# A change to a kernel

A Trainium2 kernel in Tile for eight cores. Each change is traced through the code before it is run; then its result is given, and at the end why.

## The inputs

From the reference program:

~~~python
kernel_name = 'mk_audio_tower_d1_tok_aud1d512_r4_1fe26c'
~~~

The reference program's inputs, by name, type and shape, before any split over the cores:

~~~text
x: bfloat16 [64, 5000]
L0_tok_weight: bfloat16 [16, 5000, 128]
L0_tok_bias: bfloat16 [16, 128]
L0_tok_mask: bfloat16 [5000, 128]
L0_attn_gamma: bfloat16 [128]
L0_attn_w_qkv: bfloat16 [128, 1536]
L0_attn_b_qkv: bfloat16 [1536]
L0_attn_w_a: bfloat16 [128, 512]
L0_attn_b_a: bfloat16 [512]
L0_attn_w_out: bfloat16 [512, 128]
L0_attn_b_out: bfloat16 [128]
L0_ffn_Ws: bfloat16 [128, 8]
L0_ffn_bs: bfloat16 [8]
L0_ffn_W1: bfloat16 [8, 128, 512]
L0_ffn_b1: bfloat16 [8, 512]
L0_ffn_W2: bfloat16 [8, 512, 128]
L0_ffn_b2: bfloat16 [8, 128]
~~~

## The kernel

This version passes the check below.

~~~python
import concourse.bass as bass
import concourse.tile as tile
from concourse import mybir
from concourse.masks import make_identity
BF = mybir.dt.bfloat16
F32 = mybir.dt.float32
U32 = mybir.dt.uint32
ALU = mybir.AluOpType
ACTF = mybir.ActivationFunctionType
PSUM = bass.MemoryType.PSUM
NOSYNC = mybir.DependencyClass.NoSync
ALL = [list(range(8))]
G8 = ("core_a", "core_b", "hbm")
CH = 5
NQ = 125
QA = 112
E = 16
B = 64
T = 128
GROUPS = (2, 2, 3, 3, 2, 1, 1, 1, 1)
BANKS = ((0, 8), (8, 14), (14, 16))
def input_shard_spec():
    return {
        "x": (None, G8),
        "L0_tok_weight": (None, G8, None),
        "L0_tok_mask": (G8, None),
    }
def after(tc, dma, inst, why, cls=mybir.DependencyClass.Sync):
    tc.add_manual_dep(dma.ins, inst.ins.name,
                      mybir.DependencyInfo(cls, mybir.DependencyReason.DATA), reason=why)
def kernel(tc, ins, outs):
    nc = tc.nc
    x, W, mask = ins["x"], ins["L0_tok_weight"], ins["L0_tok_mask"]
    out = outs[0]
    W1, W2 = ins["L0_ffn_W1"], ins["L0_ffn_W2"]
    flat = "p a b -> p (a b)"
    with tc.sbuf_pool(name="sb", bufs=1) as sb, tc.tile_pool(name="ps", bufs=1, space=PSUM) as ps:
        wz = sb.tile([128, 512], BF, name="wz")
        nc.vector.memset(wz[:], 0.0)
        nwarm = [0]
        def keep_warm(n, tag):
            if n:
                nwarm[0] += 1
                wp = ps.tile([128, 512], F32, name=f"wp{nwarm[0]}", tag=tag)
                for _ in range(n):
                    nc.tensor.matmul(wp[:], wz[:, :128], wz[:], start=True, stop=True)
        with tc.manual_schedule(engines={mybir.EngineType.PE, mybir.EngineType.DVE, mybir.EngineType.Activation, mybir.EngineType.SP}):
            wv = W[:, :, :].rearrange("e (q c) p -> q e (c p)", c=CH)
            mview = mask[:, :].rearrange("(q c) p -> q (c p)", c=CH)
            wt = sb.tile([128, E, CH * 128], BF, name="wt")
            mk = sb.tile([128, CH * 128], BF, name="mk")
            xs = sb.tile([B, NQ * CH], BF, name="xs")
            nc.scalar.dma_start(out=xs[:], in_=x[:, :])
            nc.sync.dma_start(out=mk[:QA], in_=mview[:QA])
            nc.scalar.dma_start(out=mk[QA:NQ], in_=mview[QA:])
            nc.sync.dma_start(out=wt[:QA, 0:2], in_=wv[:QA, 0:2])
            nc.scalar.dma_start(out=wt[QA:NQ, 0:4], in_=wv[QA:, 0:4])
            nc.sync.dma_start(out=wt[:QA, 2:4], in_=wv[:QA, 2:4])
            nc.scalar.dma_start(out=wt[QA:NQ, 4:], in_=wv[QA:, 4:])
            nc.scalar.preload_act_table_set("natural_log_exp_and_others")
            e0 = 0
            for n in GROUPS:
                if e0 >= 4:
                    nc.sync.dma_start(out=wt[:QA, e0:e0 + n], in_=wv[:QA, e0:e0 + n])
                e0 += n
            wa = sb.tile([128, 512], BF, name="wa")
            nc.sync.dma_start(out=wa[:], in_=ins["L0_attn_w_a"][:, :])
            wqkv = sb.tile([128, 1536], BF, name="wqkv")
            nc.sync.dma_start(out=wqkv[:], in_=ins["L0_attn_w_qkv"][:, :])
            ident = sb.tile([128, 128], BF, name="ident")
            make_identity(nc, ident[:])
            ones = sb.tile([1, 128], BF, name="ones")
            nc.vector.memset(ones[:], 1.0)
            sel = sb.tile([E, 8, E], BF, name="sel")
            nc.gpsimd.tensor_copy(out=sel[:], in_=ident[:E, :E].unsqueeze(1).to_broadcast([E, 8, E]))
            cen = sb.tile([128, 128], BF, name="cen")
            cen_i = nc.gpsimd.tensor_scalar(out=cen[:], in0=ident[:], scalar1=-1.0 / 128.0, scalar2=None, op0=ALU.add)
            tb = sb.tile([E, 128], BF, name="tb")
            after(tc, nc.gpsimd.dma_start(out=tb[:], in_=ins["L0_tok_bias"][:, :]), cen_i, 'issue order', NOSYNC)
            rows = sb.tile([1, 1536 + 512 + 128 + 8 + 128], BF, name="rows")
            off = {}
            o = 0
            for nm, n in (("L0_attn_b_qkv", 1536), ("L0_attn_b_a", 512), ("L0_attn_b_out", 128),
                          ("L0_ffn_bs", 8), ("L0_attn_gamma", 128)):
                after(tc, nc.gpsimd.dma_start(out=rows[:, o:o + n], in_=ins[nm][:].unsqueeze(0)), cen_i, 'issue order', NOSYNC)
                off[nm] = o
                o += n
            def row(nm, a, n):
                return rows[:, off[nm] + a:off[nm] + a + n]
            wsr = sb.tile([128, 8], BF, name="wsr")
            after(tc, nc.gpsimd.dma_start(out=wsr[:], in_=ins["L0_ffn_Ws"][:, :]), cen_i, 'issue order', NOSYNC)
            b1 = sb.tile([128, 512], BF, name="b1")
            nc.vector.memset(b1[:], 0.0)
            after(tc, nc.gpsimd.dma_start(out=b1[:8], in_=ins["L0_ffn_b1"][:, :]), cen_i, 'issue order', NOSYNC)
            b2 = sb.tile([128, 128], BF, name="b2")
            nc.vector.memset(b2[:], 0.0)
            after(tc, nc.gpsimd.dma_start(out=b2[:8], in_=ins["L0_ffn_b2"][:, :]), cen_i, 'issue order', NOSYNC)
            avg = sb.tile([128, 128], BF, name="avg")
            nc.vector.memset(avg[:], 1.0 / 128.0)
            tiny = sb.tile([128, 1], F32, name="tiny")
            nc.vector.memset(tiny[:], 1e-36)
            epsb = sb.tile([128, 1], F32, name="epsb")
            nc.vector.memset(epsb[:], 1e-5)
            tri = sb.tile([128, 8, 16], BF, name="tri")
            nc.vector.memset(tri[:], 1.0)
            nc.gpsimd.affine_select(out=tri[:], in_=tri[:], compare_op=ALU.is_ge, fill=0.0, base=0,
                                    pattern=[[16, 8], [1, 16]], channel_multiplier=-1)
            nc.gpsimd.affine_select(out=tri[:], in_=tri[:], compare_op=ALU.is_ge, fill=0.0, base=0,
                                    pattern=[[-16, 8], [0, 16]], channel_multiplier=1)
            cm = sb.tile([128, 64], BF, name="cm")
            trif = tri[:].rearrange(flat)
            for g in range(2):
                nc.gpsimd.tensor_copy(out=cm[g * 64:(g + 1) * 64], in_=trif[g * 64:(g + 1) * 64, g * 64:(g + 1) * 64])
            ohT = sb.tile([128, 128], BF, name="ohT")
            nc.vector.memset(ohT[:], 0.0)
            ohk = sb.tile([128, 2, 128], BF, name="ohk")
            nc.vector.memset(ohk[:], 0.0)
            io8 = sb.tile([128, 8], F32, name="io8")
            nc.gpsimd.iota(io8[:], pattern=[[1, 8]], base=0, channel_multiplier=0,
                           allow_small_or_imprecise_dtypes=True)
            onesq = sb.tile([128, 128], BF, name="onesq")
            nc.vector.memset(onesq[:], 1.0)
            pk = sb.tile([8, 2], F32, name="pk")
            nc.gpsimd.tensor_tensor(out=pk[:], in0=ident[:8, 0:2], in1=ident[:8, 2:4], op=ALU.add)
            nc.gpsimd.tensor_tensor(out=pk[:], in0=pk[:], in1=ident[:8, 4:6], op=ALU.add)
            nc.gpsimd.tensor_tensor(out=pk[:], in0=pk[:], in1=ident[:8, 6:8], op=ALU.add)
            dia = sb.tile([128, 8, 128], BF, name="dia")
            for e in range(8):
                nc.scalar.activation(out=dia[:, e], in_=ident[:], func=ACTF.Copy, scale=float(e + 1), bias=-1.0)
            keep_warm(5, "b7")
            xtp = ps.tile([128, CH, B], BF, name="xtp", tag="b0")
            xv = xs[:].rearrange("b (q c) -> b c q", c=CH)
            for c in range(CH):
                nc.tensor.transpose(xtp[:NQ, c], xv[:, c], ident[:B, :B])
            xt = sb.tile([128, CH, B], BF, name="xt")
            nc.vector.tensor_copy(out=xt[:NQ], in_=xtp[:NQ])
            keep_warm(5, "b7")
            hp = [ps.tile([128, b - a, B], F32, name=f"hp{i}", tag=t)
                  for i, ((a, b), t) in enumerate(zip(BANKS, ("b1", "b2", "b3")))]
            mine = sb.tile([128, B, E], BF, name="mine")
            recv = sb.tile([128, 8 * T], BF, name="recv")
            e0 = 0
            bk = 0
            for gi, n in enumerate(GROUPS):
                wm = sb.tile([128, n, CH * 128], BF, name=f"wm{gi}")
                nc.vector.tensor_tensor(out=wm[:NQ], in0=wt[:NQ, e0:e0 + n],
                                        in1=mk[:NQ].unsqueeze(1).to_broadcast([NQ, n, CH * 128]), op=ALU.mult)
                for k in range(n):
                    e = e0 + k
                    a, b = BANKS[bk]
                    for c in range(CH):
                        nc.tensor.matmul(hp[bk][:, e - a], wm[:NQ, k, c * 128:(c + 1) * 128], xt[:NQ, c],
                                         start=(e == a and c == 0), stop=(e == b - 1 and c == CH - 1),
                                         skip_group_check=True)
                    if e == b - 1:
                        dst = mine[:, :, a:b].rearrange("p b e -> p e b")
                        if bk < 2:
                            nc.scalar.copy(out=dst, in_=hp[bk][:])
                        else:
                            nc.vector.tensor_copy(out=dst, in_=hp[bk][:])
                        bk += 1
                e0 += n
                keep_warm((1, 2, 2, 1, 0, 0, 0, 0, 0)[gi], "b7")
            with tc.collective(replica_groups=ALL, shared_outs=[recv[:]], sems=1) as cc:
                (rs,) = cc.sems
                inc = cc.remote_dma_broadcast_einops(recv[:], mine[:].rearrange("p b e -> p (b e)"), remote_sem=rs,
                                                     rearrange="R p (S t) -> S p (R t)")
                cc.wait_inc(rs, inc, acquire=[recv[:]])
            bt = sb.tile([128, 128], BF, name="bt")
            btp = ps.tile([128, 128], F32, name="btp", tag="b5")
            nc.tensor.matmul(btp[:], tb[:], sel[:].rearrange("k a b -> k (a b)"), start=True, stop=True)
            nc.scalar.copy(out=bt[:], in_=btp[:])
            gp = ps.tile([128, 17], F32, name="gp", tag="b0")
            nc.tensor.matmul(gp[:, 0:1], row("L0_attn_gamma", 0, 128), ones[:, :1], start=True, stop=False,
                             skip_group_check=True)
            nc.tensor.matmul(gp[:, 1:9], ones[:], row("L0_ffn_bs", 0, 8), start=False, stop=False, skip_group_check=True)
            nc.tensor.matmul(gp[:, 9:17], cen[:], wsr[:], start=False, stop=True, skip_group_check=True)
            gps = sb.tile([128, 17], F32, name="gps")
            nc.scalar.copy(out=gps[:], in_=gp[:, 0:17])
            gam = gps[:, 0:1]
            bsb = gps[:, 1:9]
            wsc = gps[:, 9:17]
            qp = ps.tile([128, 4, 128], F32, name="qp", tag="b3")
            kp = ps.tile([128, 4, 128], F32, name="kp", tag="b4")
            vp = ps.tile([128, 512], F32, name="vp", tag="b6")
            az = ps.tile([128, 512], F32, name="az", tag="b1")
            nc.tensor.matmul(vp[:], ones[:], row("L0_attn_b_qkv", 1024, 512), start=True, stop=False)
            for c in range(4):
                nc.tensor.matmul(kp[:, c], row("L0_attn_b_qkv", 512 + c * 128, 128), ones[:], start=(c == 0), stop=False,
                                 skip_group_check=True)
            nc.tensor.matmul(az[:], ones[:], row("L0_attn_b_a", 0, 512), start=True, stop=False, skip_group_check=True)
            for c in range(4):
                nc.tensor.matmul(qp[:, c], row("L0_attn_b_qkv", c * 128, 128), ones[:], start=(c == 0), stop=False,
                                 skip_group_check=True)
            h = ps.tile([128, 128], F32, name="h", tag="b7")
            hT = ps.tile([128, 128], F32, name="hT", tag="b0")
            nc.tensor.matmul(h[:], ones[:], row("L0_attn_b_out", 0, 128), start=True, stop=False, skip_group_check=True)
            nc.tensor.matmul(hT[:], row("L0_attn_b_out", 0, 128), ones[:], start=True, stop=False, skip_group_check=True)
            keep_warm(3, "b2")
            blocks = [bt[:]] + [recv[:, r * T:(r + 1) * T] for r in range(8)]
            hv = ps.tile([128, 2, 128], F32, name="hv", tag="b5")
            hc, var = hv[:, 0], hv[:, 1]
            def residual(bs):
                for i in bs:
                    nc.tensor.matmul(h[:], blocks[i], ident[:], start=False, stop=False, skip_group_check=True)
                    nc.tensor.matmul(hT[:], ident[:], blocks[i], start=False, stop=False, skip_group_check=True)
            for i, blk in enumerate(blocks):
                red = nc.tensor.matmul(hc, cen[:], blk, start=(i == 0), stop=(i == 8))
            sq = sb.tile([128, 128], BF, name="sq")
            nc.scalar.activation(out=sq[:], in_=hc, func=ACTF.Square)
            gh = sb.tile([128, 128], F32, name="gh")
            nc.vector.tensor_scalar(out=gh[:], in0=hc, scalar1=gam, scalar2=None, op0=ALU.mult)
            residual(range(0, 2))
            nc.tensor.matmul(var, avg[:], sq[:], start=True, stop=True)
            lv = sb.tile([128, 128], F32, name="lv")
            nc.scalar.activation(out=lv[:], in_=var, func=ACTF.Ln, bias=tiny[:])
            sbc = sb.tile([128, 128], F32, name="sbc")
            nc.scalar.activation(out=sbc[:], in_=lv[:], func=ACTF.Exp, scale=-0.5)
            xT = sb.tile([128, 128], BF, name="xT")
            nc.vector.scalar_tensor_tensor(out=xT[:], in0=sbc[:], scalar=(1e-5 * 1e-24 / 128.0) ** -0.5, in1=gh[:],
                                           op0=ALU.min, op1=ALU.mult)
            residual(range(2, 9))
            wo = sb.tile([128, 4, 128], BF, name="wo")
            after(tc, nc.sync.dma_start(out=wo[:], in_=ins["L0_attn_w_out"][:, :].rearrange("(c p) d -> p c d", p=128)),
                  red, "behind the exchange")
            w1 = sb.tile([128, 8, 512], BF, name="w1")
            w2 = sb.tile([128, 8, 4, 128], BF, name="w2")
            w1v = W1[:, :, :].rearrange("e d f -> d e f")
            w2v = W2[:, :, :].rearrange("e (p c) d -> p e c d", c=4)
            for i in range(2):
                after(tc, nc.sync.dma_start(out=w1[:, i * 4:(i + 1) * 4], in_=w1v[:, i * 4:(i + 1) * 4]),
                      red, "behind the exchange")
            for i in range(2):
                after(tc, nc.sync.dma_start(out=w2[:, i * 4:(i + 1) * 4], in_=w2v[:, i * 4:(i + 1) * 4]),
                      red, "behind the exchange")
            for i in range(2):
                f = slice(i * 256, (i + 1) * 256)
                nc.tensor.matmul(az[:, f], xT[:], wa[:, f], start=False, stop=True, skip_group_check=True)
            for c in range(4):
                nc.tensor.matmul(kp[:, c], wqkv[:, 512 + c * 128:512 + (c + 1) * 128], xT[:], start=False, stop=(c == 3),
                                 skip_group_check=True)
            for c in range(4):
                nc.tensor.matmul(qp[:, c], wqkv[:, c * 128:(c + 1) * 128], xT[:], start=False, stop=(c == 3),
                                 skip_group_check=True)
            u = sb.tile([128, 512], BF, name="u")
            uc = sb.tile([128, 512], BF, name="uc")
            la = sb.tile([128, 512], BF, name="la")
            L = [ps.tile([128, 2, 128], F32, name=f"L{i}", tag=("b2", "b5")[i]) for i in range(2)]
            qb = sb.tile([128, 4, 128], BF, name="qb")
            ac = sb.tile([128, 4, 128], BF, name="ac")
            ai = sb.tile([128, 4, 128], F32, name="ai")
            qs = sb.tile([128, 4, 128], BF, name="qs")
            ks = sb.tile([128, 4, 128], BF, name="ks")
            vs = sb.tile([128, 512], BF, name="vs")
            for i in range(2):
                f = slice(i * 256, (i + 1) * 256)
                nc.scalar.activation(out=u[:, f], in_=az[:, f], func=ACTF.Exp, scale=-1.0)
                nc.vector.tensor_scalar(out=uc[:, f], in0=u[:, f], scalar1=1e10 - 1.0, scalar2=None, op0=ALU.min)
            for i in range(2):
                f = slice(i * 256, (i + 1) * 256)
                nc.scalar.activation(out=la[:, f], in_=uc[:, f], func=ACTF.Ln, bias=1.0)
                for c in (2 * i, 2 * i + 1):
                    nc.tensor.matmul(L[i][:, c % 2], la[:, c * 128:(c + 1) * 128], trif, start=(c % 2 == 0),
                                     stop=(c % 2 == 1), skip_group_check=True)
            nc.vector.tensor_scalar(out=qb[:], in0=qp[:], scalar1=0.125, scalar2=None, op0=ALU.mult)
            nc.tensor.matmul(vp[:], xT[:], wqkv[:, 1024:1536], start=False, stop=True)
            for i in range(2):
                s = slice(2 * i, 2 * i + 2)
                nc.scalar.activation(out=ai[:, s], in_=L[i][:], func=ACTF.Exp)
                nc.vector.scalar_tensor_tensor(out=ks[:, s], in0=ai[:, s], scalar=1e8, in1=kp[:, s],
                                               op0=ALU.min, op1=ALU.mult)
                nc.scalar.activation(out=ac[:, s], in_=L[i][:], func=ACTF.Exp, scale=-1.0)
                nc.vector.tensor_tensor(out=qs[:, s], in0=qb[:, s], in1=ac[:, s], op=ALU.mult)
            nc.scalar.copy(out=vs[:], in_=vp[:])
            cmv = cm[:].unsqueeze(1).to_broadcast([128, 2, 64])
            keep_warm(2, "b5")
            sc_ = [ps.tile([128, 4, 64], F32, name=f"s{par}", tag=("b1", "b2")[par]) for par in range(2)]
            at = [sb.tile([128, 4, 64], BF, name=f"at{par}") for par in range(2)]
            for i in range(2):
                cc_ = slice(2 * i, 2 * i + 2)
                for c in (2 * i, 2 * i + 1):
                    for par in range(2):
                        lo = par * 64
                        for g in range(2):
                            tk = slice(g * 64, (g + 1) * 64)
                            nc.tensor.matmul(sc_[par][tk, c], ks[lo:lo + 64, c, tk], qs[lo:lo + 64, c, tk],
                                             start=True, stop=True)
                for par in range(2):
                    nc.vector.tensor_tensor(out=at[par][:, cc_], in0=sc_[par][:, cc_], in1=cmv, op=ALU.mult)
            keep_warm(1, "b6")
            os_ = sb.tile([128, 4, 128], BF, name="os_")
            for g in range(2):
                tk = slice(g * 64, (g + 1) * 64)
                op_ = ps.tile([128, 4, 64], F32, name=f"op{g}", tag=f"b{3 + g}")
                for c in range(4):
                    for par in range(2):
                        hd = 2 * c + par
                        nc.tensor.matmul(op_[par * 64:(par + 1) * 64, c], vs[tk, hd * 64:(hd + 1) * 64], at[par][tk, c],
                                         start=True, stop=True)
                if g == 0:
                    nc.scalar.copy(out=os_[:, :, tk], in_=op_[:])
                else:
                    nc.vector.tensor_copy(out=os_[:, :, tk], in_=op_[:])
            keep_warm(1, "b6")
            for c in range(4):
                nc.tensor.matmul(h[:], os_[:, c], wo[:, c], start=False, stop=(c == 3), skip_group_check=True)
            for c in range(4):
                nc.tensor.matmul(hT[:], wo[:, c], os_[:, c], start=False, stop=(c == 3), skip_group_check=True)
            st2 = sb.tile([128, 6], F32, name="st2")
            mv2 = sb.tile([128, 2], F32, name="mv2")
            nc.vector.bn_stats(out=st2[:], in_=h[:])
            nc.vector.bn_aggr(out=mv2[:], in_=st2[:])
            ln2 = sb.tile([128, 1], F32, name="ln2")
            rs2 = sb.tile([128, 1], F32, name="rs2")
            hh = sb.tile([128, 128], F32, name="hh")
            nc.scalar.copy(out=hh[:], in_=hT[:])
            nc.scalar.activation(out=ln2[:], in_=mv2[:, 1:2], func=ACTF.Ln, bias=epsb[:])
            nc.scalar.activation(out=rs2[:], in_=ln2[:], func=ACTF.Exp, scale=-0.5)
            rl = ps.tile([128, 8], F32, name="rl", tag="b5")
            nc.tensor.matmul(rl[:], hh[:], wsc, start=True, stop=True)
            lgs = sb.tile([128, 8], F32, name="lgs")
            nc.vector.scalar_tensor_tensor(out=lgs[:], in0=rl[:], scalar=rs2[:], in1=bsb, op0=ALU.mult, op1=ALU.add)
            m8 = sb.tile([128, 8], F32, name="m8")
            nc.vector.max(out=m8[:], in_=lgs[:])
            i8 = sb.tile([128, 8], U32, name="i8")
            nc.vector.max_index(out=i8[:], in_max=m8[:], in_values=lgs[:])
            idf = sb.tile([128, 1], F32, name="idf")
            nc.vector.tensor_copy(out=idf[:], in_=i8[:, 0:1])
            nmr = sb.tile([128, 1], F32, name="nmr")
            nc.gpsimd.tensor_scalar(out=nmr[:], in0=mv2[:, 0:1], scalar1=rs2[:], scalar2=-1.0, op0=ALU.mult, op1=ALU.mult)
            x2 = sb.tile([128, 128], BF, name="x2")
            nc.scalar.activation(out=x2[:], in_=h[:], func=ACTF.Identity, scale=rs2[:], bias=nmr[:])
            nc.scalar.preload_act_table(ACTF.Gelu)
            keep_warm(4, "b6")
            D = sb.tile([128, 8, 128], BF, name="D")
            xm = sb.tile([128, 8, 128], BF, name="xm")
            xmps = []
            for i in range(4):
                ee = slice(i * 2, (i + 1) * 2)
                nc.vector.tensor_scalar(out=D[:, ee], in0=dia[:, ee], scalar1=idf[:], scalar2=None, op0=ALU.is_equal)
                xmp = ps.tile([128, 256], F32, name=f"xmp{i}", tag=f"b{1 + i}")
                nc.tensor.matmul(xmp[:], x2[:], D[:, ee].rearrange(flat), start=True, stop=True)
                xmps.append(xmp)
            ohb = sb.tile([128, 8], BF, name="ohb")
            nc.gpsimd.tensor_scalar(out=ohb[:], in0=io8[:], scalar1=idf[:], scalar2=None, op0=ALU.is_equal)
            ohp = ps.tile([8, 128], BF, name="ohp", tag="b4")
            for i in (0, 1, 3, 2):
                ee = slice(i * 2, (i + 1) * 2)
                if i % 2 == 0:
                    nc.vector.tensor_copy(out=xm[:, ee].rearrange(flat), in_=xmps[i][:])
                else:
                    nc.scalar.copy(out=xm[:, ee].rearrange(flat), in_=xmps[i][:])
            zs = [ps.tile([128, 128], F32, name=f"z{c}", tag=f"b{(6, 0, 1, 2)[c]}") for c in range(4)]
            gts = []
            def up(c, es):
                for e in es:
                    nc.tensor.matmul(zs[c][:], w1[:, e, bass.ds(c, 128, step=4)], xm[:, e], start=(e == 0), stop=(e == 7),
                                     skip_group_check=True)
            for c in range(4):
                up(c, (0, 1))
            Dq = sb.tile([128, 4, 128], BF, name="Dq")
            Dp = D[:].rearrange("p (q k) t -> p k q t", k=2)
            nc.vector.tensor_tensor(out=Dq[:], in0=Dp[:, 0], in1=Dp[:, 1], op=ALU.add)
            obp = ps.tile([128, 4, 128], F32, name="obp", tag="b5")
            nc.tensor.transpose(ohp[:], ohb[:], ident[:])
            nc.vector.tensor_copy(out=ohT[:8], in_=ohp[:])
            for k in range(2):
                nc.vector.tensor_scalar(out=ohk[:8, k], in0=ohT[:8], scalar1=pk[:, k:k + 1], scalar2=None, op0=ALU.mult)
            for c in range(4):
                up(c, (2, 3))
            nc.tensor.matmul(obp[:], onesq[:], Dq[:].rearrange(flat), start=True, stop=True)
            obc = sb.tile([128, 4, 128], BF, name="obc")
            nc.scalar.copy(out=obc[:], in_=obp[:])
            for c in range(4):
                nc.tensor.matmul(zs[c][:], b1[:, bass.ds(c, 128, step=4)], ohT[:], start=False, stop=False,
                                 skip_group_check=True)
            y = ps.tile([128, 256], F32, name="y", tag="b3")
            for k in range(2):
                nc.tensor.matmul(y[:, k * 128:(k + 1) * 128], ohk[:, k], b2[:], start=(k == 0), stop=False,
                                 skip_group_check=True)
            sh = sb.tile([128, 8], F32, name="sh")
            nc.vector.tensor_scalar(out=sh[:], in0=lgs[:], scalar1=m8[:, 0:1], scalar2=None, op0=ALU.subtract)
            th = sb.tile([128, 8], F32, name="th")
            nc.scalar.activation(out=th[:], in_=sh[:], func=ACTF.Tanh, scale=0.5)
            den = sb.tile([128, 8], F32, name="den")
            nc.vector.tensor_scalar(out=den[:], in0=th[:], scalar1=-1.0, scalar2=1.0, op0=ALU.mult, op1=ALU.add)
            rden = sb.tile([128, 8], F32, name="rden")
            nc.vector.reciprocal(out=rden[:], in_=den[:])
            ex = sb.tile([128, 8], F32, name="ex")
            nc.vector.scalar_tensor_tensor(out=ex[:], in0=th[:], scalar=1.0, in1=rden[:], op0=ALU.add, op1=ALU.mult)
            ssum = sb.tile([128, 1], F32, name="ssum")
            nc.vector.tensor_reduce(out=ssum[:], in_=ex[:], axis=mybir.AxisListType.X, op=ALU.add)
            pm = sb.tile([128, 1], F32, name="pm")
            nc.vector.reciprocal(out=pm[:], in_=ssum[:])
            h2s = sb.tile([128, 128], F32, name="h2s")
            nc.scalar.copy(out=h2s[:], in_=h[:])
            pp = sb.tile([128, 2], F32, name="pp")
            ohv = ohb[:].rearrange("p (q k) -> p k q", k=2)
            nc.vector.tensor_reduce(out=pp[:], in_=ohv, axis=mybir.AxisListType.X, op=ALU.add)
            nc.vector.tensor_scalar(out=pp[:], in0=pp[:], scalar1=pm[:], scalar2=None, op0=ALU.mult)
            for c in range(4):
                up(c, range(4, 8))
                gt_ = sb.tile([128, 128], BF, name=f"g{c}")
                nc.scalar.activation(out=gt_[:], in_=zs[c][:], func=ACTF.Gelu)
                gm = sb.tile([128, 4, 128], BF, name=f"gm{c}")
                nc.vector.tensor_tensor(out=gm[:], in0=obc[:], in1=gt_[:].unsqueeze(1).to_broadcast([128, 4, 128]),
                                        op=ALU.mult)
                gts.append(gm)
            for c in range(4):
                for q in range(4):
                    nc.tensor.matmul(y[:], gts[c][:, q], w2[:, 2 * q:2 * q + 2, c], start=False, stop=(c == 3 and q == 3),
                                     skip_group_check=True)
            ya = sb.tile([128, 128], F32, name="ya")
            nc.vector.scalar_tensor_tensor(out=ya[:], in0=y[:, 0:128], scalar=pp[:, 0:1], in1=h2s[:], op0=ALU.mult, op1=ALU.add)
            fin = sb.tile([128, 128], BF, name="fin")
            nc.vector.scalar_tensor_tensor(out=fin[:], in0=y[:, 128:256], scalar=pp[:, 1:2], in1=ya[:], op0=ALU.mult, op1=ALU.add)
            allr = sb.tile([128, 8 * 128], BF, name="allr")
            with tc.collective(replica_groups=ALL, shared_outs=[allr[:]], sems=1) as cc:
                (rs,) = cc.sems
                inc = cc.remote_dma_broadcast_einops(allr[:], fin[:], remote_sem=rs,
                                                     repeat="R (a b) p -> S (R a) (b p)", sizes={"b": 8})
                cc.wait_inc(rs, inc, acquire=[allr[:]])
            nc.sync.dma_start(out=out[:, :, :].rearrange("b e p -> (b e p)").rearrange("(q f) -> q f", q=128), in_=allr[:])
~~~

## The check

Each version is built for the chip and then run in the instruction-level simulator with its race detector on. The run must end, and the outputs must be finite and agree with the reference within bounds. A version can fail by a data race, a semaphore race, a deadlock, NaN or inf, wrong values, a read of memory that it has not written, or a refusal by the build. The simulator fills memory that was never written with NaN and refuses most reads of bytes that still belong to an earlier tile. Tile gives a tile its slot at its first write; tiles of one tag take their slots in the order in which the code first writes them, while other ready work may be reordered; a deadlock over slots is found when the kernel is built. The race detector takes semaphore waits and drains, with what follows from them, as order. Queue order serves between TensorE's matmuls and transposes, except in the row-tile case below; on another engine it does not order a compute instruction's write after an earlier compute instruction's read, whatever the distance. It also counts as data races, when nothing orders them, two engines on one PSUM bank and 32-partition quadrant, reads included; two matmuls from different row tiles of one tiling mode into one bank and quadrant; and two Pool instructions in which different Q7 cores both read or both write the same 16 partitions, the cores being counted from each operand's start partition. A wait on an engine's compute instruction covers its earlier compute instructions. Most reads of SBUF or PSUM bytes last written under another tensor's name are refused, padding included.

## Change 1, to the kernel above

~~~diff
--- before.py
+++ after.py
@@ -127,14 +127,14 @@
             dia = sb.tile([128, 8, 128], BF, name="dia")
             for e in range(8):
                 nc.scalar.activation(out=dia[:, e], in_=ident[:], func=ACTF.Copy, scale=float(e + 1), bias=-1.0)
-            keep_warm(5, "b7")
+            keep_warm(5, "b4")
             xtp = ps.tile([128, CH, B], BF, name="xtp", tag="b0")
             xv = xs[:].rearrange("b (q c) -> b c q", c=CH)
             for c in range(CH):
                 nc.tensor.transpose(xtp[:NQ, c], xv[:, c], ident[:B, :B])
             xt = sb.tile([128, CH, B], BF, name="xt")
             nc.vector.tensor_copy(out=xt[:NQ], in_=xtp[:NQ])
-            keep_warm(5, "b7")
+            keep_warm(5, "b4")
             hp = [ps.tile([128, b - a, B], F32, name=f"hp{i}", tag=t)
                   for i, ((a, b), t) in enumerate(zip(BANKS, ("b1", "b2", "b3")))]
             mine = sb.tile([128, B, E], BF, name="mine")
@@ -160,7 +160,7 @@
                             nc.vector.tensor_copy(out=dst, in_=hp[bk][:])
                         bk += 1
                 e0 += n
-                keep_warm((1, 2, 2, 1, 0, 0, 0, 0, 0)[gi], "b7")
+                keep_warm((1, 2, 2, 1, 0, 0, 0, 0, 0)[gi], "b4")
             with tc.collective(replica_groups=ALL, shared_outs=[recv[:]], sems=1) as cc:
                 (rs,) = cc.sems
                 inc = cc.remote_dma_broadcast_einops(recv[:], mine[:].rearrange("p b e -> p (b e)"), remote_sem=rs,
@@ -209,9 +209,10 @@
             sq = sb.tile([128, 128], BF, name="sq")
             nc.scalar.activation(out=sq[:], in_=hc, func=ACTF.Square)
             gh = sb.tile([128, 128], F32, name="gh")
-            nc.vector.tensor_scalar(out=gh[:], in0=hc, scalar1=gam, scalar2=None, op0=ALU.mult)
+            gh_op = nc.vector.tensor_scalar(out=gh[:], in0=hc, scalar1=gam, scalar2=None, op0=ALU.mult)
             residual(range(0, 2))
-            nc.tensor.matmul(var, avg[:], sq[:], start=True, stop=True)
+            var_mm = nc.tensor.matmul(var, avg[:], sq[:], start=True, stop=True)
+            tc.declare_no_dep(var_mm.ins, gh_op.ins, reason="disjoint columns of the bank")
             lv = sb.tile([128, 128], F32, name="lv")
             nc.scalar.activation(out=lv[:], in_=var, func=ACTF.Ln, bias=tiny[:])
             sbc = sb.tile([128, 128], F32, name="sbc")
@@ -273,25 +274,26 @@
                 nc.vector.tensor_tensor(out=qs[:, s], in0=qb[:, s], in1=ac[:, s], op=ALU.mult)
             nc.scalar.copy(out=vs[:], in_=vp[:])
             cmv = cm[:].unsqueeze(1).to_broadcast([128, 2, 64])
-            keep_warm(2, "b5")
-            sc_ = [ps.tile([128, 4, 64], F32, name=f"s{par}", tag=("b1", "b2")[par]) for par in range(2)]
+            keep_warm(3, "b3")
             at = [sb.tile([128, 4, 64], BF, name=f"at{par}") for par in range(2)]
             for i in range(2):
                 cc_ = slice(2 * i, 2 * i + 2)
+                sc_ = [ps.tile([128, 2, 64], F32, name=f"s{i}{par}", tag=(("b1", "b3"), ("b2", "b5"))[i][par])
+                       for par in range(2)]
                 for c in (2 * i, 2 * i + 1):
                     for par in range(2):
                         lo = par * 64
                         for g in range(2):
                             tk = slice(g * 64, (g + 1) * 64)
-                            nc.tensor.matmul(sc_[par][tk, c], ks[lo:lo + 64, c, tk], qs[lo:lo + 64, c, tk],
+                            nc.tensor.matmul(sc_[par][tk, c % 2], ks[lo:lo + 64, c, tk], qs[lo:lo + 64, c, tk],
                                              start=True, stop=True)
                 for par in range(2):
-                    nc.vector.tensor_tensor(out=at[par][:, cc_], in0=sc_[par][:, cc_], in1=cmv, op=ALU.mult)
+                    nc.vector.tensor_tensor(out=at[par][:, cc_], in0=sc_[par][:], in1=cmv, op=ALU.mult)
             keep_warm(1, "b6")
             os_ = sb.tile([128, 4, 128], BF, name="os_")
             for g in range(2):
                 tk = slice(g * 64, (g + 1) * 64)
-                op_ = ps.tile([128, 4, 64], F32, name=f"op{g}", tag=f"b{3 + g}")
+                op_ = ps.tile([128, 4, 64], F32, name=f"op{g}", tag=("b4", "b1")[g])
                 for c in range(4):
                     for par in range(2):
                         hd = 2 * c + par
@@ -331,7 +333,7 @@
             x2 = sb.tile([128, 128], BF, name="x2")
             nc.scalar.activation(out=x2[:], in_=h[:], func=ACTF.Identity, scale=rs2[:], bias=nmr[:])
             nc.scalar.preload_act_table(ACTF.Gelu)
-            keep_warm(4, "b6")
+            keep_warm(3, "b6")
             D = sb.tile([128, 8, 128], BF, name="D")
             xm = sb.tile([128, 8, 128], BF, name="xm")
             xmps = []
~~~

### Trace

1. The hunks, in diff order.
   - Three `keep_warm` calls before and inside the weight loop: their `wp` tiles move from tag `b7` to `b4`.
   - `gh_op` and `var_mm` get names, and `tc.declare_no_dep(var_mm.ins, gh_op.ins, ...)` is added. This touches tile `hv` (tag `b5`), whose halves are `hc` and `var`.
   - `keep_warm(2, "b5")` becomes `keep_warm(3, "b3")`.
   - The score tiles go from two of `[128, 4, 64]` to four of `[128, 2, 64]`: s00 on b1, s01 on b3, s10 on b2, s11 on b5. The index becomes `c % 2`.
   - `op_` moves from b3/b4 to b4/b1.
   - `keep_warm(4, "b6")` becomes 3.

2. Warm-up on b4. Does a `wp` tile block `kp`? The b4 tiles in order of first write are the `wp` tiles, `kp`, `op0`, `xmp3`, `ohp`. Each `wp` is written only by `nc.tensor.matmul(wp[:], wz[:, :128], wz[:], start=True, stop=True)` and nothing reads it. The next writer is TensorE as well, and queue order serves there. `kp` opens with `start=(c == 0)`, which clears the bits of the whole 2 KiB bank, so nothing of `wp` is added. On b7, `h` is now the first tile, and it opens with `start=True`. Closed.

3. The declared non-dependency. `hv` is `[128, 2, 128]` F32, 256 × 4 = 1024 bytes per partition, so `hc` (bytes 0–511) and `var` (bytes 512–1023) share one bank on all four quadrants. The accesses in code order:
   - TensorE: nine `red` matmuls into `hc`.
   - ScalarE: `nc.scalar.activation(out=sq[:], in_=hc, func=ACTF.Square)`.
   - VectorE: `gh_op`, reading `in0=hc`.
   - TensorE: `residual(range(0, 2))`, into `h` (b7) and `hT` (b0).
   - TensorE: `var_mm`, writing `var`.
   - ScalarE: `Ln`, reading `var`.

   The bytes of `var_mm` and `gh_op` are disjoint, as the reason string says. The Trainium skill's PSUM page says that a different address in the same bank and quadrant still collides, and that TensorE writing against a VectorE read there raises `PSUM_COLLISION`. The check counts the same pair as a data race. Disjoint columns therefore do not answer the question; an order must exist.

4. Does another edge order `gh_op` before `var_mm`? The operands of `var_mm` are `avg` (an early VectorE memset), `sq` (ScalarE) and `var`. Its wait on `sq` covers ScalarE up to the Square, which does not depend on `gh_op`; the Square stands before it in the code and reads the same bank first. `gh_op` itself needs `red`, `gam` (from `gps`, ScalarE) and, for the bank, the Square. So both `gh_op` and `var_mm` become ready when the Square completes.

   The TensorE instructions between them are four matmuls: `blocks[0]` and `blocks[1]`, each into `h` and `hT`. They read `bt`, `recv`, `ident`, none of which `gh_op` writes. No TensorE wait on VectorE at or past `gh_op` comes from them. The first TensorE consumer of anything behind `gh_op` is the `az` matmul through `xT`, which is after `var_mm`.

5. Could the order run the other way, `var_mm` before `gh_op`? `gh_op` reads `hc`, last written by `red`, and `gam`. Neither carries a wait on `var_mm`. The direct edge between `var_mm` and `gh_op` was the only one, and the added line names exactly that pair. The two run on different engines, so no queue relates them. The accesses are unordered on one bank and on four quadrants.

   In time they also come close: `gh_op` is a VectorE read of 128 fp32 columns starting at the end of the Square, and `var_mm` starts at the same event if the four residual matmuls are through. An overlap is likely, and a detector working on waits needs no overlap.

6. `Ln` reads `var` on ScalarE against `gh_op` on VectorE in the same bank. The pair of `Ln` and `gh_op` is not named in the declaration, so Tile's same-bank edge between them stays. No further fault.

7. Score tiles. For i = 0, c = 0, 1 go to columns 0, 1 of s00 and s01; for i = 1, c = 2, 3 give `c % 2` = 0, 1 of s10 and s11. Each g fills 64 partitions and 64 columns, so all 128 × 2 × 64 elements are written before `in0=sc_[par][:]` reads. Its shape [128, 2, 64] equals that of `cmv` and of `at[par][:, cc_]`. Row tiles: `lo` is 0 for par 0 and 64 for par 1, and the two parities lie in different banks (b1 against b3, b2 against b5). Clean.

8. Slots for these tiles.
   - b1: `az` is last read by the `Exp` into `u`; then s00, then `op1`, whose `at` operands already wait on the multiply that reads s00.
   - b3: `qp` is last read by `qb`; then the three-matmul `wp`, then s01.
   - b2 and b5: L0 and L1 are last read by the `ac` activations, which stand earlier in the code; then s10 and s11.
   - b4: `kp` is last read by the second `ks`; then `op0`.

   After them come `rl` on b5 and `xmp0`–`xmp3` on b1–b4, each behind reads issued earlier. No tile waits on a later reader, so no cycle appears.

9. `op_` with g = 0 uses partitions 0–63 of `vs` and `at` as rows, g = 1 uses 64–127; b4 and b1 keep these row tiles apart. `op1` on b1 (row tile 64) follows s00 (row tile 0), with the VectorE multiply between them as a wait. The last hunk only removes one warm-up matmul. Both close.

10. Weighing. The bank moves hold at every trip. The declaration takes away the one edge between a VectorE read and a TensorE write in the bank of `hv`, and neither `sq` nor the residual matmuls replace it. The forecast is a data race report of the bank-conflict kind on `hv`, between `gh_op` and `var_mm`, on every schedule. Values would probably stay right if no collision were modelled, so the race comes first.

Verdict before the run: it fails with a data race (chance of passing: 5 in 100).

### Result

The version failed with a data race.

~~~text
concourse.bass_interp.WorkerRaceCondition: Worker process crashed during simulation: 1 (exit code 1), 3 (exit code 1), 4 (exit code 1), 5 (exit code 1), 6 (exit code 1), 7 (exit code 1), 8 (exit code 1)
Worker 1 raised bass_rust.PsumBankConflict: PSUM bank conflict (core 0): DVE READ(hv_360) and the earlier PE WRITE(hv_360) both use PSUM bank 5, partitions 0-31, and nothing orders them: the earlier instruction is PE instruction #268 and engine DVE is only synchronized with PE instructions through #258. Two engines may not access one 2048-byte PSUM bank within the same 32-partition quadrant at the same time, reads included and whether or not their bytes overlap (here partitions 0-127 on PE and 0-127 on DVE): the bank is one single-ported RAM per partition and the hardware does not arbitrate. O [cut]
Prior Instruction I-378 :  PE Matmult wait:S[Activation_88]>=13 out=[dt.float32@hv_360_set+128:[[256, 128], [1, 128]]] in=[dt.bfloat16@sq_370_set:[[128, 128], [1, 128]], dt.bfloat16@avg_153_set:[[128, 128], [1, 128]]] start_tensor_calc=True stop_tensor_calc=True tile_size=(128, 128) tile_position=(0, 0) ldweights=False  update:S[PE_88]++1 layer=timed_kernel
Current Instruction I-373 : DVE TensorScalarPtr wait:S[Activation_88]>=13 out=[dt.float32@gh_372_set:[[128, 128], [1, 128]]] in=[dt.float32@hv_360_set:[[256, 128], [1, 128]], dt.float32@gps_336_set:[[17, 128], [1, 1]]] op0=AluOpType.mult reverse0=False op1=AluOpType.bypass reverse1=False apply_transpose=False is_tensor_scalar_addr=False is_scalar_tensor_tensor=False is_tensor_tensor_scan=False negate_second_output=False  update:S[DVE_88]++1 layer=timed_kernel
Prior Instruction Traceback:
File "kernel.py", line 214, in kernel_k
~~~

## Trying a fix

Steps 3 to 5 found it: PE I-378 (#268) writes hv_360 at +128, `var`; DVE I-373 reads `hc` in bank 5. Both wait only for Activation_88>=13, and DVE knows PE through #258. The message is cut. Separate banks cure this and leave `var_mm` independent of `gh_op`.

~~~diff
--- before.py
+++ after.py
@@ -199,6 +199,7 @@
             keep_warm(3, "b2")
             blocks = [bt[:]] + [recv[:, r * T:(r + 1) * T] for r in range(8)]
-            hv = ps.tile([128, 2, 128], F32, name="hv", tag="b5")
-            hc, var = hv[:, 0], hv[:, 1]
+            hv = ps.tile([128, 128], F32, name="hv", tag="b5")
+            vr = ps.tile([128, 128], F32, name="vr", tag="b2")
+            hc, var = hv[:], vr[:]
             def residual(bs):
                 for i in bs:
@@ -213,5 +214,4 @@
             residual(range(0, 2))
             var_mm = nc.tensor.matmul(var, avg[:], sq[:], start=True, stop=True)
-            tc.declare_no_dep(var_mm.ins, gh_op.ins, reason="disjoint columns of the bank")
             lv = sb.tile([128, 128], F32, name="lv")
             nc.scalar.activation(out=lv[:], in_=var, func=ACTF.Ln, bias=tiny[:])
~~~

With `vr` on b2, `var_mm` and `gh_op` share no bank, so no declaration is needed. On b2 the first writes run `hp1`, the three-matmul `wp`, `vr`, `L0`; `Ln` reads `vr` long before `la` is ready for `L0`, so no slot cycle arises. All 128 columns are written before that read. The remaining risk is a fault in the moved score, `op_` or warm-up tiles that the first report hid; steps 7 to 9 hold there. Chance of passing: 91 in 100.

The patched version passed the check.

The run confirms that the version with `hc` on b5 and `var` on b2 passes; it was not run on a chip. The patch cures the fault: the two accesses no longer share a bank, and the freedom that the change sought between `gh_op` and `var_mm` stays. Only the declaration goes, and one tag now carries one more tile. `L0` must follow the `Ln` that reads `vr`, but it already did through `la`. The printed code has no second such declaration.

## Why change 1 failed

The deciding rule stands in the check and in the Trainium skill's PSUM page: two engines may not use one bank and quadrant at once, whether or not their bytes overlap. In the kernel before the change, Tile's same-bank dependency ordered these two accesses, and nothing else did.

A run on a chip would be harmed if they overlapped: the skill page measures a collision error and mostly wrong data for the reader.

The trace in hindsight. The forecast was right, and by the right cause; steps 3 to 5 decided it. Step 5's count of four quadrants agrees with the partitions in the message.

Step 8 found no cycle over slots, and the failing version did get through the build to simulation, which settles that doubt. The moves of the score, `op_` and b4 tiles in steps 2, 7, 8 and 9 are left as they were in the patched version, which passed the check.

To carry over. When a change declares two instructions on different engines independent because their columns are disjoint, check whether the tiles share a PSUM bank and quadrant; if they do, look for another wait that orders the pair.
